# A change to a kernel

A Trainium2 kernel in raw Bass. Each change is traced through the code before it is run; then its result is given, and at the end why.

## The inputs

The reference program's inputs, by name, type and shape:

~~~text
L0_attn_a_inputs_q: float32 [4, 2048, 256]
L0_attn_a_Wq: float32 [256, 256]
L0_attn_a_bq: float32 [256]
L0_attn_a_Wk: float32 [256, 256]
L0_attn_a_bk: float32 [256]
L0_attn_a_Wv: float32 [256, 256]
L0_attn_a_bv: float32 [256]
L0_attn_a_Wo: float32 [256, 256]
L0_attn_a_bo: float32 [256]
L0_attn_b_qw: float32 [256, 256]
L0_attn_b_qb: float32 [256]
L0_attn_b_kw: float32 [256, 256]
L0_attn_b_vw: float32 [256, 256]
L0_attn_b_vb: float32 [256]
L0_attn_b_ow: float32 [256, 256]
L0_attn_b_ob: float32 [256]
L0_attn_b_lna_w: float32 [256]
L0_attn_b_lnb_w: float32 [256]
L0_attn_b_lnc_w: float32 [16]
L0_attn_b_lnd_w: float32 [16]
L0_attn_b_lqw: float32 [16, 16]
L0_attn_b_lqb: float32 [16]
L0_attn_b_lkw: float32 [16, 16]
L0_attn_b_lkb: float32 [16]
L0_attn_b_lvw: float32 [16, 16]
L0_attn_b_lvb: float32 [16]
L0_ffn_Ws1: float32 [256, 128]
L0_ffn_Ws2: float32 [128, 256]
L0_ffn_W1: float32 [8, 256, 128]
L0_ffn_W2: float32 [8, 128, 256]
L0_ffn_Wr: float32 [256, 8]
~~~

## The kernel

This version passes the check below. Parts that the changes do not touch are left out, as marked.

~~~python
from contextlib import ExitStack
import concourse.bass as bass
from concourse import mybir
F32 = mybir.dt.float32
F32R = mybir.dt.float32r
BF16 = mybir.dt.bfloat16
I32 = mybir.dt.int32
ALU = mybir.AluOpType
ACT = mybir.ActivationFunctionType
AX = mybir.AxisListType.X
P = 128
B, S, D = 4, 2048, 256
C = D // P
H, HD = 16, 16
HC = H // C
T = 4
GT = T * P
G = S // GT
NG = B * G
F = 128
NE = 8
KVW = P + HC
LN_EPS = 1e-5
NORM_EPS = 1e-6
# ... lines 25 to 30 stand in the diff
    if isinstance(value, int) and value <= 0:
        return
    eng.wait_ge(sem, value)
def hybrid_kernel(nc, x_in, Wq, bq, Wk, bk, Wv, bv, Wo, bo, qw, qb, kw, vw, vb, ow, ob,
                  lna_w, lnb_w, lnc_w, lnd_w, lqw, lqb, lkw, lkb, lvw, lvb,
                  Ws1, Ws2, W1, W2, Wr, out):
    x_dram = x_in.rearrange("b (g t p) d -> (b g) p t d", t=T, p=P)
    out_dram = out.rearrange("b (g t p) d -> (b g) p t d", t=T, p=P)
    def rows(w):
        return w.rearrange("(c p) n -> p c n", p=P)
    def row(v):
        return v.rearrange("(o n) -> o n", o=1)
    with ExitStack() as ctx:
        def sb(name, shape, dt=F32):
            return ctx.enter_context(nc.sbuf_tensor(name, shape, dt))
        def ps(name):
            return ctx.enter_context(nc.psum_tensor(name, [P, 2, 512], F32))
        def sem(name):
            return ctx.enter_context(nc.semaphore(name))
        x_all = sb("x_all", [P, NG * T, D])
        q_all = sb("q_all", [P, NG * C, GT])
        kv_all = sb("kv_all", [P, B * C, KVW])
# ... lines 53 to 60 stand in the diff
        ws2 = sb("ws2", [P, D])
        wr = sb("wr", [P, C, NE])
        wq_hi, wq_lo = sb("wq_hi", [P, C, D], F32R), sb("wq_lo", [P, C, D], F32R)
        wk_hi, wk_lo = sb("wk_hi", [P, C, D], F32R), sb("wk_lo", [P, C, D], F32R)
        routed_flag = sb("routed_flag", [1, 1], I32)
        wr_tmp = sb("wr_tmp", [P, C * NE])
        wr_max = sb("wr_max", [1, 4])
        ones_f = sb("ones_f", [P, P])
# ... lines 69 to 86 left out
        def part(n):
            a = scratch[:, used[0]:used[0] + n]
            used[0] += n
            assert used[0] <= SCR
            return a
        xn = [part(T * (D + 1)).rearrange("p (t d) -> p t d", t=T) for _ in range(2)]
        k_tok = part(T * D).rearrange("p (t d) -> p t d", t=T)
        exp_kq = part(T * D)
        exp_k = exp_kq.rearrange("p (t d) -> p t d", t=T)
# ... lines 96 to 103 stand in the diff
        o_t = part(C * GT).rearrange("p (c n) -> p c n", c=C)
        y2 = part(T * D).rearrange("p (t d) -> p t d", t=T)
        y3 = part(T * D).rearrange("p (t d) -> p t d", t=T)
        x2t = part(C * GT).rearrange("p (c n) -> p c n", c=C)
        x3t = part(C * GT).rearrange("p (c n) -> p c n", c=C)
        h2, h3 = part(GT), part(GT)
        x_out = part(T * D).rearrange("p (t d) -> p t d", t=T)
        xt_hi, xt_lo = sb("xt_hi", [P, C, GT], F32R), sb("xt_lo", [P, C, GT], F32R)
        PT, PA, PB, PG = ps("PT"), ps("PA"), ps("PB"), ps("PG")
# ... lines 113 to 142 left out
        att, dif, tmpd = [spart(D, SP) for _ in range(3)]
        dsum = spart(8, P)
        att_t = spart(C * SP).rearrange("p (c n) -> p c n", c=C)
        ys = spart(D, SP)
        xs_t = spart(C * SP).rearrange("p (c n) -> p c n", c=C)
        h_s = spart(SP)
# ... lines 149 to 154 stand in the diff
        setup_dve = sem("setup_dve")
        w_split = sem("w_split")
        bias_ready = sem("bias_ready")
        wr_sq, wr_sum, flag_ready = sem("wr_sq"), sem("wr_sum"), sem("flag_ready")
        x_loaded = [sem(f"x_loaded{g}") for g in range(G)]
        bn1, stat1, pow1, rstd1, norm1 = [sem(n) for n in ("bn1", "stat1", "pow1", "rstd1", "norm1")]
        bn2, stat2, pow2, rstd2, norm2 = [sem(n) for n in ("bn2", "stat2", "pow2", "rstd2", "norm2")]
        bn3, stat3, pow3, rstd3, norm3 = [sem(n) for n in ("bn3", "stat3", "pow3", "rstd3", "norm3")]
        t1_mm, t1_hi, t1_lo = sem("t1_mm"), sem("t1_hi"), sem("t1_lo")
        k_mm, k_exp, k_done = sem("k_mm"), sem("k_exp"), sem("k_done")
        q_mm, q_exp, q_done = sem("q_mm"), sem("q_exp"), sem("q_done")
        g_mm, g_copied, gt_mm, gt_copied, kv_mm, kv_step, kv_done = [
            sem(n) for n in ("g_mm", "g_copied", "gt_mm", "gt_copied", "kv_mm", "kv_step", "kv_done")]
        q_copied, o_mm, o_max, o_inv, o_done = [sem(n) for n in ("q_copied", "o_mm", "o_max", "o_inv", "o_done")]
        ot_mm, ot_done, w_mm, w_added = [sem(n) for n in ("ot_mm", "ot_done", "w_mm", "w_added")]
        t2_mm, t2_done, f1_mm, f1_relu, f1_sq, f2_mm, f2_added = [
            sem(n) for n in ("t2_mm", "t2_done", "f1_mm", "f1_relu", "f1_sq", "f2_mm", "f2_added")]
# ... lines 172 to 177 stand in the diff
        c_pool = sem("c_pool")
        (c_wts, c_vecs, c_xs, c_out, c_wt, c_wt_sb, c_blk, c_lt, c_lt_sb, c_stat, c_rstd, c_z, c_zt, c_zt_sb,
         c_qkv, c_qkv_sb, c_klin, c_kn, c_knt, c_kmask, c_qlin, c_var, c_rstd16, c_qn, c_qnt, c_qnt_sb, c_logit,
         c_lg, c_pr, c_prt, c_prt_sb, c_pv, c_outs, c_outt, c_qcur, c_dsum, c_diff, c_att, c_att_t, c_att_t_sb,
         c_proj, c_hid, c_relu, c_sq, c_ffn, c_final) = [sem(f"c_{n}") for n in (
# ... lines 183 to 186 left out
        waits_passed = {"sp": sem("sp_waits_passed"), "act": sem("act_waits_passed"),
                        "dve": sem("dve_waits_passed"), "pool": sem("pool_waits_passed")}
        def ge_apart(eng, name, sem_, value):
            ge(eng, sem_, value)
            if not isinstance(value, int):
                eng.sem_inc(waits_passed[name], 1)
        block = ctx.enter_context(nc.Block())
        def four(pair):
            return pair[:, :, :].rearrange("p b (t d) -> p (b t) d", d=D)
        def x_group(n):
            return x_all[:, bass.ds(n * T, T), :]
        def x_tile(n, t):
            return x_all[:, bass.ds(n * T + t, 1), :]
        def lagged(g, b, back):
            k = b - back
            gj, bj = g + k // B, k % B
            return gj * B + bj, bj * G + gj, bj
        def runs(j):
            return not isinstance(j, int) or 0 <= j < NG
        def routed_ordinal(g, b, second):
            i = g * B + b
            if not isinstance(i, int):
                return i * 2 - 4 + second
            f4, f2 = min(max(i - 3, 0), NG), min(max(i - 1, 0), NG)
            return f4 + f2 + (1 if second and 0 <= i - 3 < NG else 0)
        def per_head(ap, k, p=P):
            return ap.rearrange("p (a h o) -> p a h o", a=k, o=1).to_broadcast([p, k, HC, HD])
        @block.sync
        def _(sp):
# ... lines 216 to 227 stand in the diff
                    n = b * G + g
                    sp.wait_ge(stat1, T * (n - G + 1))
                    sp.dma_start(x_group(n), x_dram[bass.ds(n, 1)].rearrange("o p t d -> p (o t) d")).then_inc(x_loaded[g], 16)
            sp.wait_ge(flag_ready, 1)
            routed = sp.value_load(routed_flag[0:1, 0:1], min_val=0, max_val=1)
            def load_experts(k):
                with sp.If(routed > 0):
                    with sp.Fori(0, NE) as e:
                        sp.wait_ge(r_turn, k * (NE + 1) + e + 1)
                        sp.dma_start(w1e[:, :, :], W1[bass.ds(e, 1)].rearrange("o (c p) f -> p (o c) f", p=P)).then_inc(r_w, 16)
                        sp.dma_start(w2e[:, :], W2[bass.ds(e, 1)].rearrange("o f d -> f (o d)")).then_inc(r_w, 16)
                    ge_apart(sp, "sp", r_turn, (k + 1) * (NE + 1))
            def step(g, b):
                u, n, bu = lagged(g, b, 3)
                if runs(u):
                    load_experts(routed_ordinal(g, b, 0))
                    sp.wait_ge(f4_added, u + 1)
# ... lines 245 to 255 left out
            sp.wait_ge(q_copied, NG)
            for dst, w in zip(raw4, (qw, kw, vw, ow)):
                sp.dma_start(dst, rows(w)).then_inc(c_wts, 16)
            for dst, w in zip(l_rows, (lqw, lkw, lvw)):
                for h in range(HC):
                    sp.dma_start(dst[h * HD:(h + 1) * HD, :], w).then_inc(c_wts, 16)
            with nc.allow_non_contiguous_dma(reason="two short bias vectors, features on partitions"):
                for dst, v in ((qb_col, qb), (vb_col, vb)):
                    sp.dma_start(dst, v.rearrange("(c p) -> p c", p=P)).then_inc(c_vecs, 16)
# ... lines 265 to 269 left out
            for b in range(B):
                sp.dma_start(xs[b * SPT:(b + 1) * SPT, :], x_all[0:SPT, b * G * T, :]).then_inc(c_xs, 16)
            load_experts(2 * NG)
            sp.wait_ge(stored, 16 * NG)
            sp.wait_ge(c_final, 1)
            for b in range(B):
                sp.dma_start(out[b, 0:SPT, :], x_s_out[b * SPT:(b + 1) * SPT, :]).then_inc(c_out, 16)
            sp.wait_ge(c_out, 16 * B)
        @block.gpsimd
        def _(pool):
            def mask(ap, pattern, lower, upper):
                for base, mult, pat in (lower, upper):
                    pool.wait_ge(pool_setup, mask.n)
                    nc.gpsimd.affine_select(out=ap, in_=ap, compare_op=ALU.is_ge, fill=0.0, base=base,
                                            pattern=[[pat, pattern]], channel_multiplier=mult).then_inc(pool_setup, 1)
# ... lines 285 to 291 left out
            nc.gpsimd.memset(ones_f[:, :], 1.0).then_inc(consts, 1)
            nc.gpsimd.memset(ones_row[:, :], 1.0).then_inc(consts, 1)
# ... lines 294 to 297 left out
            def rstd(slot, j, stat, powed, done, normed):
# ... lines 299 to 301 left out
                nc.gpsimd.tensor_scalar(ln_rstd[:, slot, :], var, LN_EPS, None, ALU.add).then_inc(powed, 1)
                pool.wait_ge(powed, 3 * j + 1)
                nc.gpsimd.tensor_tensor(ln_rstd[:, slot, :], ln_rstd[:, slot, :], minus_half[:, 0:T], ALU.pow).then_inc(powed, 1)
                pool.wait_ge(powed, 3 * j + 2)
                nc.gpsimd.tensor_tensor(ln_shift[:, slot, :], mean, ln_rstd[:, slot, :], ALU.mult).then_inc(powed, 1)
                ge_apart(pool, "pool", powed, 3 * j + 3)
# ... lines 308 to 316 stand in the diff
            def copy_q(g, b, ahead):
                i, n, bi = lagged(g, b, -ahead)
                if runs(i):
# ... lines 320 to 325 stand in the diff
                copy_q(g, b, 1)
                i = g * B + b
                if runs(i):
                    rstd(0, i, stat2, pow2, rstd2, norm2)
# ... lines 330 to 340 left out
            def link(ins):
                ins.then_inc(c_pool, 1)
                links[0] += 1
                pool.wait_ge(c_pool, links[0])
# ... lines 345 to 358 left out
        def _(act):
            def normalise(dst, n, slot, j, ready, done):
                ge_apart(act, "act", ready, j + 1)
                for t in range(T):
                    nc.scalar.activation(dst[:, t:t + 1, 0:D], x_tile(n, t), ACT.Identity, scale=ln_rstd[:, slot, t:t + 1],
                                         bias=ln_shift[:, slot, t:t + 1]).then_inc(done, 1)
            def ln1(n, g):
                ge_apart(act, "act", g_mm, n - 1)
                normalise(xn[g % 2], n, 0, n, rstd1, norm1)
            def t1(n, g):
                act.wait_ge(t1_mm, n + 1)
                ge(act, q_mm, n)
                nc.scalar.activation(xt_hi[:, :, :], PT[:, :, :], ACT.Copy).then_inc(t1_hi, 1)
            act.wait_ge(w_loaded, 32)
# ... lines 373 to 383 stand in the diff
                    if g == 0 and not (isinstance(b, int) and b == 0):
                        transposed_g(b - 1)
                    act.wait_ge(q_mm, n + 1)
                    act.wait_ge(k_done, n + 1)
# ... lines 388 to 395 stand in the diff
                nc.scalar.activation(g_t[:, :, :], PG[:, :, 0:D], ACT.Copy).then_inc(gt_copied, 1)
            act.wait_ge(setup_dve, 1)
            pass1(0, False)
            with act.Fori(1, B - 1) as b:
# ... lines 400 to 402 left out
            act.wait_ge(flag_ready, 1)
            routed = act.value_load(routed_flag[0:1, 0:1], min_val=0, max_val=1)
            act.wait_ge(g_mm, NG)
            act.wait_ge(q_done, NG)
            def run_experts(k, n_tok, relu):
                with act.If(routed > 0):
                    act.wait_ge(r_gap_ready, k + 1)
                    nc.scalar.activation(r_gap[:, 1, :], r_gap[:, 0, :], ACT.Exp).then_inc(r_exp, 1)
                    with act.Fori(0, NE) as e:
                        act.wait_ge(r_hid, k * NE + e + 1)
                        nc.scalar.activation(relu, PT[:, 1, 0:n_tok], ACT.Relu).then_inc(r_relu, 1)
            def step(g, b):
                i = g * B + b
                u3 = lagged(g, b, 3)[0]
                if runs(u3):
                    run_experts(routed_ordinal(g, b, 0), GT, h3)
                r = lagged(g, b, 1)[0]
# ... lines 420 to 450 stand in the diff
                for b in range(B):
                    step(g, b)
            for b in range(3):
                step(G, b)
            for i, pair in enumerate((PA, PB, PT, PG)):
                act.wait_ge(c_wt, i + 1)
                nc.scalar.activation(w4t[i], pair[:, :, 0:D], ACT.Copy).then_inc(c_wt_sb, 1)
            for it in range(ITERS):
                act.wait_ge(c_qnt, it + 1)
                nc.scalar.activation(qn_t, PT[:, 1, 0:C * SP].rearrange("p (c n) -> p c n", c=C), ACT.Copy).then_inc(c_qnt_sb, 1)
# ... lines 461 to 463 left out
                nc.scalar.activation(pr_t.rearrange("p (b n) -> p b n", b=2), PG[0:SP, :, :], ACT.Copy).then_inc(c_prt_sb, 1)
            act.wait_ge(c_hid, 1)
            nc.scalar.activation(h_s, PA[:, 1, 0:SP], ACT.Relu).then_inc(c_relu, 1)
            run_experts(2 * NG, SP, h_s)
        @block.vector
        def _(dve):
            links = [0]
            def link(ins):
                ins.then_inc(c_link, 1)
                links[0] += 1
                dve.wait_ge(c_link, links[0])
            def stats(n, slot, j, bn, stat, used):
                ge_apart(dve, "dve", used, j)
                for t in range(T):
                    nc.vector.bn_stats(ln_bn[:, slot, t:t + 1, :], x_tile(n, t)).then_inc(bn, 1)
                for t in range(T):
                    ge_apart(dve, "dve", bn, T * j + t + 1)
                    nc.vector.bn_aggr(ln_mv[:, slot, t:t + 1, :], ln_bn[:, slot, t:t + 1, :]).then_inc(stat, 1)
            def ln1(n, g, b):
                dve.wait_ge(x_loaded[g % G], 16 * (b + g // G + 1))
                stats(n, 0, n, bn1, stat1, rstd1)
            def t1(n, g):
                dve.wait_ge(t1_hi, n + 1)
                ge(dve, q_mm, n)
                nc.vector.tensor_tensor(xt_lo[:, :, :], PT[:, :, :], xt_hi[:, :, :].bitcast(F32),
                                        ALU.subtract).then_inc(t1_lo, 1)
            nc.vector.memset(minus_one[:, :], -1.0).then_inc(setup_dve, 1)
            nc.vector.memset(bias3[:, :], 0.0).then_inc(setup_dve, 1)
            ln1(0, 0, 0)
# ... lines 493 to 499 stand in the diff
            link(nc.vector.tensor_tensor(bias_rows[0:3, :], bias_rows[0:3, :], bpart[0:3, 0, :], ALU.subtract))
            link(nc.vector.tensor_copy(bpart[0:3, 1, :], bias_rows[0:3, :]))
            link(nc.vector.tensor_tensor(bias_rows[0:3, :], bias_rows[0:3, :], bpart[0:3, 1, :], ALU.subtract))
            link(nc.vector.tensor_scalar(bias_rows[0:3, :], bias_rows[0:3, :], ident[0:3, 2:3], None, ALU.mult))
            link(nc.vector.scalar_tensor_tensor(bias_rows[0:3, :], bpart[0:3, 1, :], ident[0:3, 1:2], bias_rows[0:3, :], ALU.mult, ALU.add))
# ... lines 505 to 517 stand in the diff
                    n = b * G + g
                    later_batch = not (isinstance(b, int) and b == 0)
                    if g == 0 and later_batch:
                        copy_g(b - 1)
# ... lines 522 to 536 stand in the diff
                ge(dve, gt_mm, b)
                nc.vector.tensor_copy(g_sb[:, :, :], PG[:, :, 0:D + 1]).then_inc(g_copied, 1)
            def batch_kv(b):
                dve.wait_ge(kv_mm, b + 1)
                for c in range(C):
                    nc.vector.scalar_tensor_tensor(kv_tmp[:, c, :], bv_rows[:, c * P:(c + 1) * P], g_sb[:, c, D:D + 1],
                                                   PG[:, c, D:D + P], ALU.mult, ALU.add).then_inc(kv_step, 1)
                for c in range(C):
                    dve.wait_ge(kv_step, C * b + c + 1)
                    dst = kv_all[:, bass.ds(b * C + c, 1), :]
                    nc.vector.tensor_tensor(dst[:, :, 0:P].rearrange("p o (h e) -> p (o h) e", e=HD),
                                            kv_tmp[:, c, :].rearrange("p (h e) -> p h e", e=HD),
                                            head_mask[:, :].rearrange("p (h o) -> p h o", o=1).to_broadcast([P, HC, HD]),
                                            ALU.mult).then_inc(kv_done, 1)
                    nc.vector.tensor_scalar(dst[:, :, P:KVW].rearrange("p o h -> p (o h)"), head_mask[:, :],
                                            g_sb[:, c, D:D + 1], None, ALU.mult).then_inc(kv_done, 1)
# ... lines 553 to 558 left out
            dve.wait_ge(flag_ready, 1)
            routed = dve.value_load(routed_flag[0:1, 0:1], min_val=0, max_val=1)
            def run_experts(k, p, tiles, x_of, y, h):
                with dve.If(routed > 0):
                    dve.wait_ge(r_logits, k + 1)
                    nc.vector.tensor_copy(r_lg[0:p, 0:tiles, :], PT[0:p, 0, 0:tiles * NE].rearrange("p (t e) -> p t e", e=NE)).then_inc(r_step, 1)
                    ge_apart(dve, "dve", r_step, 4 * k + 1)
                    for t in range(tiles):
                        last = nc.vector.max(r_top[0:p, t, :], r_lg[0:p, t, :])
                    last.then_inc(r_step, 1)
                    dve.wait_ge(r_step, 4 * k + 2)
                    nc.vector.tensor_tensor(r_gap[0:p, 0, 0:tiles], r_top[0:p, 0:tiles, 1], r_top[0:p, 0:tiles, 0],
                                            ALU.subtract).then_inc(r_gap_ready, 1)
                    dve.wait_ge(r_exp, k + 1)
                    nc.vector.tensor_scalar(r_gap[0:p, 2, 0:tiles], r_gap[0:p, 1, 0:tiles], 1.0, None, ALU.add).then_inc(r_step, 1)
                    dve.wait_ge(r_step, 4 * k + 3)
                    nc.vector.tensor_scalar(r_gap[0:p, 3, 0:tiles], r_gap[0:p, 2, 0:tiles], 1.0, None, ALU.is_le).then_inc(r_step, 1)
                    dve.wait_ge(r_step, 4 * k + 4)
                    for t in range(tiles):
                        last = nc.vector.tensor_scalar(probs[0:p, :, t], r_lg[0:p, t, :], r_top[0:p, t, 0:1],
                                                       r_gap[0:p, 3, t:t + 1], ALU.is_ge, ALU.mult)
                    last.then_inc(r_turn, 1)
                    with dve.Fori(0, NE) as e:
                        dve.wait_ge(r_relu, k * NE + e + 1)
                        nc.vector.tensor_tensor(h, h, h, ALU.mult).then_inc(r_sq, 1)
                        dve.wait_ge(r_y, k * NE + e + 1)
                        dve.wait_ge(r_turn, k * (NE + 1) + e + 1)
                        for t in range(tiles):
                            x = x_of(t)
                            last = nc.vector.scalar_tensor_tensor(x, y[0:p, t:t + 1, :], probs[0:p, bass.ds(e, 1), t], x,
                                                                  ALU.mult, ALU.add)
                        last.then_inc(r_turn, 1)
                    ge_apart(dve, "dve", r_turn, (k + 1) * (NE + 1))
            dve.wait_ge(norm1, T * NG)
            dve.wait_ge(g_mm, NG)
            def step(g, b):
                i, n, _ = lagged(g, b, 0)
                r, nr, _ = lagged(g, b, 1)
                u, nu, _ = lagged(g, b, 2)
                v, nv, bv_ = lagged(g, b, 3)
                if runs(i):
# ... lines 600 to 607 left out
                    dve.wait_ge(o_inv, i + 1)
                    ge(dve, ot_mm, i)
                    for k0, nb, reg in regions:
                        nc.vector.tensor_tensor(o_tok[:, k0:k0 + nb, :].rearrange("p k (h e) -> p k h e", e=HD),
# ... lines 612 to 617 stand in the diff
                    nc.vector.tensor_tensor(x_out, four(PB), x_group(nv), ALU.add).then_inc(f4_added, 1)
                    ge_apart(dve, "dve", f4_added, v + 1)
                    run_experts(routed_ordinal(g, b, 0), P, T, lambda t: x_out[:, t:t + 1, :], four(PB), h3)
                if runs(r):
                    dve.wait_ge(f1_relu, r + 1)
# ... lines 623 to 641 stand in the diff
                for b in range(B):
                    step(g, b)
            for b in range(3):
                step(G, b)
# ... lines 646 to 659 left out
            def layernorm16(dst, w, k):
# ... lines 661 to 664 left out
                nc.vector.reduce_sum(st16[2], heads(sq16), AX).then_inc(c_var, 1)
# ... lines 666 to 670 left out
            for rows16, blk in zip(l_rows, l_blk):
                nc.vector.tensor_tensor(blk.rearrange("p (h e) -> p h e", e=HD),
                                        rows16.rearrange("p (o e) -> p o e", o=1).to_broadcast([P, HC, HD]),
                                        head_mask[:, :].rearrange("p (h o) -> p h o", o=1).to_broadcast([P, HC, HD]),
                                        ALU.mult).then_inc(c_blk, 1)
# ... lines 676 to 706 left out
            for it in range(ITERS):
# ... lines 708 to 724 left out
                if it < ITERS - 1:
                    dve.wait_ge(c_outt, it + 1)
                    nc.vector.tensor_tensor(qcur_t, PB[:, 1, 0:C * SP].rearrange("p (c n) -> p c n", c=C), qcur_t, ALU.add).then_inc(c_qcur, 1)
                if it == 1:
                    link(nc.vector.tensor_tensor(dif, outs[1], outs[0], ALU.subtract))
                    nc.vector.tensor_reduce(dsum[0:SP, 0:1], dif, AX, ALU.add, apply_absolute_value=True).then_inc(c_dsum, 1)
# ... lines 731 to 736 left out
            nc.vector.scalar_tensor_tensor(att, outs[2], dsum[0:SP, 4:5], tmpd, ALU.mult, ALU.add).then_inc(c_att, 1)
            dve.wait_ge(c_att_t, 1)
            nc.vector.tensor_copy(att_t, PT[:, 1, 0:C * SP].rearrange("p (c n) -> p c n", c=C)).then_inc(c_att_t_sb, 1)
# ... lines 740 to 745 left out
            nc.vector.tensor_copy(xs_t, PT[:, 0, 0:C * SP].rearrange("p (c n) -> p c n", c=C)).then_inc(c_zt_sb, 1)
            dve.wait_ge(c_relu, 1)
            nc.vector.tensor_tensor(h_s, h_s, h_s, ALU.mult).then_inc(c_sq, 1)
# ... lines 749 to 753 left out
        def _(pe):
            mm = nc.tensor.matmul
            def t1(n, g):
                pe.wait_ge(norm1, T * (n + 1))
                ge(pe, t1_lo, n)
                for c in range(C):
# ... lines 760 to 770 stand in the diff
            def k_product(n, g):
                pe.wait_ge(t1_lo, n + 1)
                ge(pe, k_done, n)
                for t in range(T):
                    dst = four(PB)[:, t, :]
                    mm(dst, ones_row[:, 0:P], bias3[:, D:2 * D], start=True, stop=False)
# ... lines 777 to 806 left out
            def kv_product(b):
                pe.wait_ge(gt_copied, b + 1)
                for c in range(C):
                    for i in range(C):
                        last = mm(PG[:, c, D:D + P], g_t[:, i, c * P:(c + 1) * P], wv[:, i, c * P:(c + 1) * P],
                                  start=(i == 0), stop=(i == C - 1))
                last.then_inc(kv_mm, 1)
            def pass1(b, last):
                for g in range(G):
                    n = b * G + g
                    later_batch = g == 0 and not (isinstance(b, int) and b == 0)
                    k_product(n, g)
# ... lines 819 to 829 stand in the diff
                pass1(b, False)
            pass1(B - 1, True)
            g_transposes(B - 1)
            kv_product(B - 1)
            pe.wait_ge(flag_ready, 1)
            routed = pe.value_load(routed_flag[0:1, 0:1], min_val=0, max_val=1)
            def run_experts(k, p, tiles, xt, y, h, free):
                with pe.If(routed > 0):
                    for s, v in free:
                        ge(pe, s, v)
                    for t in range(tiles):
                        for c in range(C):
                            last = mm(PT[0:p, 0, t * NE:(t + 1) * NE], xt[:, c, t * P:t * P + p], wr[:, c, :],
                                      start=(c == 0), stop=(c == C - 1))
                    last.then_inc(r_logits, 1)
                    with pe.Fori(0, NE) as e:
                        pe.wait_ge(r_w, 32 * (k * NE + e + 1))
                        for c in range(C):
                            last = mm(PT[:, 1, 0:tiles * p], w1e[:, c, :], xt[:, c, :], start=(c == 0), stop=(c == C - 1))
                        last.then_inc(r_hid, 1)
                        pe.wait_ge(r_sq, k * NE + e + 1)
                        for t in range(tiles):
                            last = mm(y[0:p, t, :], h[:, t * P:t * P + p], w2e[:, :], start=True, stop=True)
                        last.then_inc(r_y, 1)
                    pe.wait_ge(r_turn, (k + 1) * (NE + 1))
            pe.wait_ge(kv_done, 2 * C * B)
            pe.wait_ge(q_done, NG)
            pe.wait_ge(k_done, NG)
            def transposes(dst, src, done):
                for c in range(C):
# ... lines 860 to 893 stand in the diff
                    pe.wait_ge(norm2, T * (r + 1))
                    ge(pe, t3_done, i - 2)
                    if runs(i):
                        pe.wait_ge(o_done, 3 * i + 1)
                    transposes(PT, y2, t2_mm)
                if runs(i):
                    pe.wait_ge(o_done, 3 * (i + 1))
                    ge(pe, f2_added, i - 1)
                    for c in range(C):
                        for t in range(T):
# ... lines 904 to 936 stand in the diff
                for b in range(B):
                    step(g, b)
            for b in range(3):
                step(G, b)
# ... lines 941 to 945 left out
            pe.wait_ge(f4_added, NG)
# ... lines 947 to 958 left out
            special_transposes(PT[:, 0, C * SP:2 * C * SP], zb).then_inc(c_zt, 1)
# ... lines 960 to 1038 left out
~~~

## The check

Each version is built for the chip and then run in the instruction-level simulator with its race detector on. The run must end, and the outputs must be finite and agree with the reference within bounds. A version can fail by a data race, a semaphore race, a deadlock, NaN or inf, wrong values, a read of memory that it has not written, or a refusal by the build. The simulator fills memory that was never written with NaN and refuses most reads of bytes that still belong to an earlier tile.

## Change 1, to the kernel above

~~~diff
--- before.py
+++ after.py
@@ -25,6 +25,7 @@
 SPT = 16
 SP = B * SPT
 ITERS = 3
+WR_COL = 480
 THRESH, FACTOR = 0.01, 0.1
 WR_NORM2_BOUND = (16.0 / (2.0 * D ** 0.5)) ** 2
 def ge(eng, sem, value):
@@ -53,8 +54,8 @@
         ident = sb("ident", [P, P])
         head_mask = sb("head_mask", [P, HC])
         ones_row = sb("ones_row", [P, GT], BF16)
-        bias3 = sb("bias3", [P, 4 * D], BF16)
-        bv_rows = sb("bv_rows", [P, D])
+        bias3 = sb("bias3", [P, 2 * D], BF16)
+        bv_rows, bo_rows, ob_rows = [sb(n, [P, D]) for n in ("bv_rows", "bo_rows", "ob_rows")]
         wv = sb("wv", [P, C, D])
         wo = sb("wo", [P, C, D])
         ws1 = sb("ws1", [P, C, F])
@@ -96,8 +97,8 @@
         exp_q = exp_kq.rearrange("p (c n) -> p c n", c=C)
         wq_raw = part(C * D).rearrange("p (c n) -> p c n", c=C)
         wk_raw = part(C * D).rearrange("p (c n) -> p c n", c=C)
-        bias_rows = part(4 * D)
-        bpart = part(4 * D).bitcast(BF16).rearrange("p (k n) -> p k n", k=2)
+        bias_rows = part(2 * D)
+        bpart = part(2 * D).bitcast(BF16).rearrange("p (k n) -> p k n", k=2)
         used[0] = 0
         q_cur = [part(C * GT).rearrange("p (c n) -> p c n", c=C) for _ in range(2)]
         o_tok = part(T * D).rearrange("p (k n) -> p k n", k=T * C)
@@ -149,6 +150,7 @@
         x_s_out = spart(D, SP)
         w_loaded = sem("w_loaded")
         w2_loaded = sem("w2_loaded")
+        wr_loaded = sem("wr_loaded")
         bias_loaded = sem("bias_loaded")
         consts = sem("consts")
         pool_setup = sem("pool_setup")
@@ -172,6 +174,7 @@
         t3_mm, t3_done, f3_mm, f3_relu, f3_sq, f4_mm, f4_added = [
             sem(n) for n in ("t3_mm", "t3_done", "f3_mm", "f3_relu", "f3_sq", "f4_mm", "f4_added")]
         stored = sem("stored")
+        bo_added, ob_added = sem("bo_added"), sem("ob_added")
         r_logits, r_step, r_gap_ready, r_exp, r_turn, r_w, r_hid, r_relu, r_sq, r_y = [
             sem(n) for n in ("r_logits", "r_step", "r_gap_ready", "r_exp", "r_turn", "r_w", "r_hid", "r_relu", "r_sq", "r_y")]
         c_link = sem("c_link")
@@ -216,12 +219,14 @@
             sp.dma_start(x_all[:, 0:T, :], x_dram[0]).then_inc(x_loaded[0], 16)
             for dst, w in ((wq_raw, Wq), (wk_raw, Wk)):
                 sp.dma_start(dst, rows(w)).then_inc(w_loaded, 16)
-            for i, v in enumerate((bq, bk, bo, ob)):
+            for i, v in enumerate((bq, bk)):
                 sp.dma_start(bias_rows[0:3, i * D:(i + 1) * D], row(v).to_broadcast([3, D])).then_inc(bias_loaded, 16)
+            sp.dma_start(wr[:, :, :], rows(Wr)).then_inc(wr_loaded, 16)
             for g in range(1, G):
                 sp.dma_start(x_all[:, g * T:(g + 1) * T, :], x_dram[g]).then_inc(x_loaded[g], 16)
-            for dst, w in ((wr[:, :, :], rows(Wr)), (wv[:, :, :], rows(Wv)), (wo[:, :, :], rows(Wo)),
-                           (ws1[:, :, :], rows(Ws1)), (ws2[:, :], Ws2), (bv_rows[:, :], row(bv).to_broadcast([P, D]))):
+            for dst, w in ((wv[:, :, :], rows(Wv)), (wo[:, :, :], rows(Wo)),
+                           (ws1[:, :, :], rows(Ws1)), (ws2[:, :], Ws2), (bv_rows[:, :], row(bv).to_broadcast([P, D])),
+                           (bo_rows[:, :], row(bo).to_broadcast([P, D])), (ob_rows[:, :], row(ob).to_broadcast([P, D]))):
                 sp.dma_start(dst, w).then_inc(w2_loaded, 16)
             with sp.Fori(1, B) as b:
                 for g in range(G):
@@ -308,9 +313,18 @@
                 nc.gpsimd.tensor_scalar(ln_shift[:, slot, :], ln_shift[:, slot, :], -1.0, None, ALU.mult).then_inc(done, 1)
             def ln1(n):
                 rstd(0, n, stat1, pow1, rstd1, norm1)
+            def add_row(n, rows_, done):
+                nc.gpsimd.tensor_tensor(x_group(n), x_group(n), rows_[:, :].rearrange("p (o d) -> p o d", o=1).to_broadcast([P, T, D]),
+                                        ALU.add).then_inc(done, 1)
+            def add_bo(n):
+                ge_apart(pool, "pool", norm1, T * (n + 1))
+                add_row(n, bo_rows, bo_added)
             ln1(0)
+            pool.wait_ge(w2_loaded, 16 * 7)
             with pool.Fori(1, NG) as n:
                 ln1(n)
+                add_bo(n - 1)
+            add_bo(NG - 1)
             pool.wait_ge(g_mm, NG)
             pool.wait_ge(q_done, NG)
             pool.wait_ge(norm1, T * NG)
@@ -320,6 +334,10 @@
                     ge(pool, o_mm, i - 1)
                     nc.gpsimd.tensor_copy(q_cur[bi % 2], q_all[:, bass.ds(n * C, C), :]).then_inc(q_copied, 1)
             def step(g, b):
+                r, nr, _ = lagged(g, b, 1)
+                if runs(r):
+                    ge_apart(pool, "pool", norm2, T * (r + 1))
+                    add_row(nr, ob_rows, ob_added)
                 u = lagged(g, b, 2)[0]
                 if runs(u):
                     rstd(1, u, stat3, pow3, rstd3, norm3)
@@ -373,11 +391,12 @@
             for hi, raw in ((wq_hi, wq_raw), (wk_hi, wk_raw)):
                 nc.scalar.activation(hi[:, :, :], raw, ACT.Copy).then_inc(w_split, 1)
             ln1(0, 0)
-            ln1(1, 1)
             t1(0, 0)
             def pass1(b, last):
                 for g in range(G):
                     n = b * G + g
+                    if not (last and g == G - 1):
+                        ln1(n + 1, g + 1)
                     act.wait_ge(k_mm, n + 1)
                     ge(act, q_done, n)
                     nc.scalar.activation(exp_k, four(PB), ACT.Exp, bias=minus_one[:, 0:1]).then_inc(k_exp, 1)
@@ -388,8 +407,6 @@
                     nc.scalar.activation(exp_q, PA[:, :, :], ACT.Exp, bias=minus_one[:, 0:1]).then_inc(q_exp, 1)
                     if not (last and g == G - 1):
                         t1(n + 1, g + 1)
-                    if not (last and g >= G - 2):
-                        ln1(n + 2, g + 2)
             def transposed_g(b):
                 act.wait_ge(gt_mm, b + 1)
                 ge(act, kv_mm, b)
@@ -420,31 +437,32 @@
                 if runs(r):
                     act.wait_ge(t2_mm, r + 1)
                     ge(act, f1_mm, r)
-                    nc.scalar.activation(x2t, PT[:, :, :], ACT.Copy).then_inc(t2_done, 1)
+                    for c in range(C):
+                        nc.scalar.activation(x2t[:, c, :], PT[:, c, :], ACT.Copy).then_inc(t2_done, 1)
                 if runs(i):
                     act.wait_ge(ot_mm, i + 1)
                     ge(act, w_mm, i)
                     nc.scalar.activation(o_t, PG[:, :, :], ACT.Copy).then_inc(ot_done, 1)
                 u, nu, _ = lagged(g, b, 2)
-                if runs(u):
-                    ge(act, t3_mm, u)
-                    normalise(y3, nu, 1, u, rstd3, norm3)
                 if runs(r):
                     act.wait_ge(f1_mm, r + 1)
                     ge(act, f2_mm, r)
                     nc.scalar.activation(h2, PA[:, 0, :], ACT.Relu).then_inc(f1_relu, 1)
                 if runs(u):
+                    ge(act, t3_mm, u)
+                    normalise(y3, nu, 1, u, rstd3, norm3)
                     act.wait_ge(t3_mm, u + 1)
                     ge(act, f3_mm, u)
                     nc.scalar.activation(x3t, PT[:, :, :], ACT.Copy).then_inc(t3_done, 1)
+                if runs(r):
+                    run_experts(routed_ordinal(g, b, 1), GT, h2)
+                if runs(u):
                     act.wait_ge(f3_mm, u + 1)
                     ge(act, f4_mm, u)
                     nc.scalar.activation(h3, PA[:, 1, :], ACT.Relu).then_inc(f3_relu, 1)
                 if runs(i):
                     ge(act, t2_mm, i)
                     normalise(y2, lagged(g, b, 0)[1], 0, i, rstd2, norm2)
-                if runs(r):
-                    run_experts(routed_ordinal(g, b, 1), GT, h2)
             for b in range(B):
                 step(0, b)
             with act.Fori(1, G) as g:
@@ -493,7 +511,7 @@
             for i, (lo, hi, raw) in enumerate(((wq_lo, wq_hi, wq_raw), (wk_lo, wk_hi, wk_raw))):
                 dve.wait_ge(w_split, i + 1)
                 nc.vector.tensor_tensor(lo[:, :, :], raw, hi[:, :, :].bitcast(F32), ALU.subtract).then_inc(setup_dve, 1)
-            dve.wait_ge(bias_loaded, 64)
+            dve.wait_ge(bias_loaded, 32)
             dve.wait_ge(consts, 5)
             link(nc.vector.tensor_scalar(bias_rows[0:3, 0:2 * D], bias_rows[0:3, 0:2 * D], 1.0, None, ALU.add))
             link(nc.vector.tensor_copy(bpart[0:3, 0, :], bias_rows[0:3, :]))
@@ -505,13 +523,9 @@
             nc.vector.scalar_tensor_tensor(bias3[0:3, :], bpart[0:3, 0, :], ident[0:3, 0:1], bias_rows[0:3, :],
                                            ALU.mult, ALU.add).then_inc(bias_ready, 1)
             ln1(1, 1, 0)
-            dve.wait_ge(w2_loaded, 96)
+            dve.wait_ge(wr_loaded, 16)
             nc.vector.tensor_tensor(wr_tmp[:, :], wr[:, :, :].rearrange("p c e -> p (c e)"),
                                     wr[:, :, :].rearrange("p c e -> p (c e)"), ALU.mult).then_inc(wr_sq, 1)
-            dve.wait_ge(wr_sum, 1)
-            link(nc.vector.reduce_max(wr_max[0:1, 0:1], PG[0:1, 0, 0:NE], AX))
-            link(nc.vector.tensor_scalar(wr_max[0:1, 1:2], wr_max[0:1, 0:1], WR_NORM2_BOUND, None, ALU.is_lt))
-            nc.vector.tensor_scalar(routed_flag[0:1, 0:1], wr_max[0:1, 1:2], -1.0, 1.0, ALU.mult, ALU.add).then_inc(flag_ready, 1)
             t1(0, 0)
             def pass1(b, last):
                 for g in range(G):
@@ -522,15 +536,22 @@
                     dve.wait_ge(k_exp, n + 1)
                     ge(dve, g_mm, n)
                     nc.vector.scalar_tensor_tensor(k_tok, exp_k, 1.0, four(PB), ALU.min, ALU.max).then_inc(k_done, 1)
+                    if not (last and g >= G - 2):
+                        ln1(n + 2, g + 2, b)
+                    if g == 0 and later_batch:
+                        batch_kv(b - 1)
                     dve.wait_ge(q_exp, n + 1)
                     nc.vector.scalar_tensor_tensor(q_all[:, bass.ds(n * C, C), :], exp_q, 1.0, PA[:, :, :],
                                                    ALU.min, ALU.max).then_inc(q_done, 1)
                     if not (last and g == G - 1):
                         t1(n + 1, g + 1)
-                    if g == 0 and later_batch:
-                        batch_kv(b - 1)
-                    if not (last and g >= G - 2):
-                        ln1(n + 2, g + 2, b)
+                    if not later_batch and g == 0:
+                        column_norms()
+            def column_norms():
+                dve.wait_ge(wr_sum, 1)
+                link(nc.vector.reduce_max(wr_max[0:1, 0:1], PG[0:1, 1, WR_COL:WR_COL + NE], AX))
+                link(nc.vector.tensor_scalar(wr_max[0:1, 1:2], wr_max[0:1, 0:1], WR_NORM2_BOUND, None, ALU.is_lt))
+                nc.vector.tensor_scalar(routed_flag[0:1, 0:1], wr_max[0:1, 1:2], -1.0, 1.0, ALU.mult, ALU.add).then_inc(flag_ready, 1)
             def copy_g(b):
                 dve.wait_ge(g_mm, (b + 1) * G)
                 ge(dve, kv_done, 2 * C * b)
@@ -612,6 +633,8 @@
                                                 reg.rearrange("p (k w) -> p k w", w=KVW)[:, :, 0:P].rearrange("p k (h e) -> p k h e", e=HD),
                                                 norm_inv[:, k0:k0 + nb, :].unsqueeze(3).to_broadcast([P, nb, HC, HD]),
                                                 ALU.mult).then_inc(o_done, 1)
+                if runs(u):
+                    stats(nu, 1, u, bn3, stat3, rstd3)
                 if runs(v):
                     dve.wait_ge(f4_mm, v + 1)
                     ge(dve, stored, 16 * v)
@@ -623,19 +646,19 @@
                     nc.vector.tensor_tensor(h2, h2, h2, ALU.mult).then_inc(f1_sq, 1)
                 if runs(i):
                     dve.wait_ge(w_mm, i + 1)
+                    dve.wait_ge(bo_added, NG)
                     nc.vector.tensor_tensor(x_group(n), four(PB), x_group(n), ALU.add).then_inc(w_added, 1)
                     dve.wait_ge(w_added, i + 1)
                     stats(n, 0, i, bn2, stat2, rstd2)
+                if runs(r):
+                    dve.wait_ge(f2_mm, r + 1)
+                    dve.wait_ge(ob_added, r + 1)
+                    nc.vector.tensor_tensor(x_group(nr), four(PG), x_group(nr), ALU.add).then_inc(f2_added, 1)
+                    ge_apart(dve, "dve", f2_added, r + 1)
+                    run_experts(routed_ordinal(g, b, 1), P, T, lambda t: x_tile(nr, t), four(PG), h2)
                 if runs(u):
                     dve.wait_ge(f3_relu, u + 1)
                     nc.vector.tensor_tensor(h3, h3, h3, ALU.mult).then_inc(f3_sq, 1)
-                if runs(r):
-                    dve.wait_ge(f2_mm, r + 1)
-                    dve.wait_ge(norm2, T * (r + 1))
-                    nc.vector.tensor_tensor(x_group(nr), four(PG), x_group(nr), ALU.add).then_inc(f2_added, 1)
-                    ge_apart(dve, "dve", f2_added, r + 1)
-                    run_experts(routed_ordinal(g, b, 1), P, T, lambda t: x_tile(nr, t), four(PG), h2)
-                    stats(nr, 1, r, bn3, stat3, rstd3)
             for b in range(B):
                 step(0, b)
             with dve.Fori(1, G) as g:
@@ -760,11 +783,12 @@
                     for t in range(T):
                         last = nc.tensor.transpose(PT[:, c, t * P:(t + 1) * P], xn[g % 2][:, t, c * P:(c + 1) * P], ident[:, :])
                 last.then_inc(t1_mm, 1)
+            def column_norms():
+                pe.wait_ge(wr_sq, 1)
+                for c in range(C):
+                    last = mm(PG[0:P, 1, WR_COL:WR_COL + NE], ones_f[:, :], wr_tmp[:, c * NE:(c + 1) * NE], start=(c == 0), stop=(c == C - 1))
+                last.then_inc(wr_sum, 1)
             pe.wait_ge(consts, 5)
-            pe.wait_ge(wr_sq, 1)
-            for c in range(C):
-                last = mm(PG[0:P, 0, 0:NE], ones_f[:, :], wr_tmp[:, c * NE:(c + 1) * NE], start=(c == 0), stop=(c == C - 1))
-            last.then_inc(wr_sum, 1)
             t1(0, 0)
             pe.wait_ge(setup_dve, 4)
             pe.wait_ge(bias_ready, 1)
@@ -819,11 +843,14 @@
                     if later_batch:
                         g_transposes(b - 1)
                     q_product(n, g)
+                    if later_batch:
+                        kv_product(b - 1)
                     if not (last and g == G - 1):
                         t1(n + 1, g + 1)
-                    if later_batch:
-                        kv_product(b - 1)
+                    if g == 0 and later_batch:
                         pe.wait_ge(kv_done, 2 * C * b)
+                    elif g == 0:
+                        column_norms()
                     g_product(n, g)
             pass1(0, False)
             with pe.Fori(1, B - 1) as b:
@@ -860,34 +887,33 @@
                     for t in range(T):
                         last = nc.tensor.transpose(dst[:, c, t * P:(t + 1) * P], src[:, t, c * P:(c + 1) * P], ident[:, :])
                 last.then_inc(done, 1)
-            def hidden(dst, xt, done):
+            def hidden(dst, xt, done, copied, before, each):
                 for c in range(C):
+                    if c == 0 or each:
+                        pe.wait_ge(copied, before + c + 1)
                     last = mm(dst, ws1[:, c, :], xt[:, c, :], start=(c == 0), stop=(c == C - 1))
                 last.then_inc(done, 1)
-            def down(pair, h, done, bias):
+            def down(pair, h, done):
                 for t in range(T):
-                    dst = four(pair)[:, t, :]
-                    if bias is not None:
-                        mm(dst, ones_row[:, 0:P], bias, start=True, stop=False)
-                    last = mm(dst, h[:, t * P:(t + 1) * P], ws2[:, :], start=(bias is None), stop=True)
+                    last = mm(four(pair)[:, t, :], h[:, t * P:(t + 1) * P], ws2[:, :], start=True, stop=True)
                 last.then_inc(done, 1)
             def step(g, b):
                 i, r, u, v = (lagged(g, b, back)[0] for back in range(4))
                 if runs(i):
                     pe.wait_ge(q_copied, i + 1)
                     ge(pe, f1_relu, i - 1)
-                    ge(pe, f3_relu, i - 2)
                     ge(pe, t3_done, i - 2)
-                    for t in range(T):
-                        for c in range(C):
-                            k = t * C + c
-                            dst = PA[:, k // 3, (k % 3) * KVW:(k % 3 + 1) * KVW] if k < 6 else PT[:, 0, (k - 6) * KVW:(k - 5) * KVW]
-                            last = mm(dst, q_cur[b % 2][:, c, t * P:(t + 1) * P], kv_all[:, b * C + c, :], start=True, stop=True)
+                    for k in (0, 1, 2, 6, 7, 3, 4, 5):
+                        t, c = k // C, k % C
+                        if k == 3:
+                            ge(pe, f3_relu, i - 2)
+                        dst = PA[:, k // 3, (k % 3) * KVW:(k % 3 + 1) * KVW] if k < 6 else PT[:, 0, (k - 6) * KVW:(k - 5) * KVW]
+                        last = mm(dst, q_cur[b % 2][:, c, t * P:(t + 1) * P], kv_all[:, b * C + c, :], start=True, stop=True)
                     last.then_inc(o_mm, 1)
                 if runs(v):
                     pe.wait_ge(f3_sq, v + 1)
                     ge(pe, w_added, min(i, NG) if isinstance(i, int) else i)
-                    down(PB, h3, f4_mm, None)
+                    down(PB, h3, f4_mm)
                     run_experts(routed_ordinal(g, b, 0), P, T, x3t, four(PB), h3,
                                 [(f4_added, v + 1), (t3_done, v + 1)] + ([(o_done, 3 * (i + 1))] if runs(i) else []))
                 if runs(r):
@@ -904,33 +930,30 @@
                             last = nc.tensor.transpose(PG[:, c, t * P:(t + 1) * P], o_tok[:, t * C + c, :], ident[:, :])
                     last.then_inc(ot_mm, 1)
                 if runs(r):
-                    pe.wait_ge(t2_done, r + 1)
-                    hidden(PA[:, 0, :], x2t, f1_mm)
-                if runs(u):
-                    pe.wait_ge(norm3, T * (u + 1))
-                    if runs(r):
-                        pe.wait_ge(t2_done, r + 1)
-                    transposes(PT, y3, t3_mm)
+                    hidden(PA[:, 0, :], x2t, f1_mm, t2_done, C * r, 1)
                 if runs(i):
                     pe.wait_ge(ot_done, i + 1)
                     ge(pe, f4_added, i - 2)
                     for t in range(T):
                         dst = four(PB)[:, t, :]
-                        mm(dst, ones_row[:, 0:P], bias3[:, 2 * D:3 * D], start=True, stop=False)
                         for c in range(C):
-                            last = mm(dst, o_t[:, c, t * P:(t + 1) * P], wo[:, c, :], start=False, stop=(c == C - 1))
+                            last = mm(dst, o_t[:, c, t * P:(t + 1) * P], wo[:, c, :], start=(c == 0), stop=(c == C - 1))
                     last.then_inc(w_mm, 1)
                 if runs(u):
-                    pe.wait_ge(t3_done, u + 1)
-                    hidden(PA[:, 1, :], x3t, f3_mm)
+                    pe.wait_ge(norm3, T * (u + 1))
+                    if runs(r):
+                        pe.wait_ge(t2_done, C * (r + 1))
+                    transposes(PT, y3, t3_mm)
                 if runs(r):
                     pe.wait_ge(f1_sq, r + 1)
                     if runs(i):
                         pe.wait_ge(ot_done, i + 1)
                     ge(pe, f2_added, r)
-                    down(PG, h2, f2_mm, bias3[:, 3 * D:4 * D])
+                    down(PG, h2, f2_mm)
                     run_experts(routed_ordinal(g, b, 1), P, T, x2t, four(PG), h2,
-                                [(f2_added, r + 1)] + ([(t3_done, u + 1)] if runs(u) else [(t2_done, r + 1)]))
+                                [(f2_added, r + 1)] + ([(t3_done, u + 1)] if runs(u) else [(t2_done, C * (r + 1))]))
+                if runs(u):
+                    hidden(PA[:, 1, :], x3t, f3_mm, t3_done, u, 0)
             for b in range(B):
                 step(0, b)
             with pe.Fori(1, G) as g:
~~~

### Trace

1. Hunks in order.
 - `WR_COL = 480` is new. `bias3`, `bias_rows` and `bpart` shrink from 4D to 2D. `bo_rows` and `ob_rows` [P, D] are new. Semaphores `wr_loaded`, `bo_added` and `ob_added` are new.
 - SP: the `Wr` load moves to `wr_loaded`. `w2_loaded` now counts seven transfers.
 - Pool: `add_row` adds bo and ob into `x_all`.
 - ACT: `ln1(n+1)` moves to the head of each pass1 trip. `t2_done` counts per c. Relu and normalise order changes, and the second experts block moves before `f3_relu`.
 - DVE: the norm check moves into pass1 trip 0 and reads `PG[0:1, 1, 480:488]`. `batch_kv` and `ln1` move earlier. `stats` for slot 1 moves one step later. Waits on `bo_added` and `ob_added` appear.
 - PE: `column_norms` moves before `g_product(0,0)` and writes PG bank 1. kv, hidden, down and the o products are reordered, and bias matmuls are dropped.

2. Bias shapes. `part(2 * D)` is 512 fp32, or 1024 bf16, viewed as k=2, n=512. `bias_rows[0:3, 0:2 * D]` is 512 wide, so the shapes agree. Two loads give 32 for `bias_loaded`, matching `wait_ge(bias_loaded, 32)`. The remaining visible reader is `bias3[:, D:2 * D]`, which is in range. `bias3` saves 1 KiB and the rows add 2 KiB; the SBUF total cannot be formed.

3. Who orders wv, wo, ws1, ws2 and bv_rows now that DVE's wait for 96 is gone? Pool has `pool.wait_ge(w2_loaded, 16 * 7)` before `ln1(1)`, and seven loads give 112. rstd1 reaches 2 only after it. ACT's normalise of group 1 needs rstd1 ≥ 2, and PE's t1(1,1) needs `norm1` ≥ 8. The first `kv_product` and `batch_kv` come in batch 1, so the chain covers them. `wr` is read after `wr_loaded` 16.

4. bo add. Pool waits `norm1, T * (n + 1)`, so ACT has finished reading group n, and DVE's stats preceded rstd1. The operands are SBUF fp32, legal for Pool. DVE's residual waits `bo_added, NG` = 16; the loop adds 15 and the tail adds 1. The SP loads of x precede the stats, so no load overwrites the sum.

5. ob add. At i=1, r=0: Pool waits `norm2` ≥ 4, ACT's last work of step 0, which needs rstd2 from Pool step 0. There is no cycle. DVE waits `ob_added, r + 1` before adding PG, which also covers the dropped `norm2` wait. At i=NG, r=15, the count is 16.

6. pass1 on ACT. Trip n calls `ln1(n+1)`, waiting `g_mm` ≥ n, so `g_product(n-1)` has released the xn buffer of that parity. Trip 0 waits for nothing; trip 5 needs 5; trip 15 skips. rstd1 for n+1 needs DVE stats issued in trip n-1. No cycle.

7. DVE's `batch_kv(b-1)` now precedes `wait_ge(q_exp, n+1)`. PE runs g_transposes, q_product, then kv_product, and kv_product needs only `gt_copied`. ACT does `transposed_g` before waiting `q_mm`. q_product depends on earlier q work, not on this trip's `q_exp`. It progresses.

8. `column_norms` on PE in trip 0: `mm(PG[0:P, 1, WR_COL:WR_COL + NE], ...)` then `last.then_inc(wr_sum, 1)`. Next in program order is `g_product(n, g)`, which accumulates G in both banks of PG; `copy_g` reads `PG[:, :, 0:D + 1]`. Its body is left out. Columns 480:488 are disjoint from 0:257, and the norm group is closed before G's first start, so values survive.

9. Is DVE's read ordered with those writes? DVE does `wait_ge(wr_sum, 1)` and `reduce_max(... PG[0:1, 1, WR_COL:WR_COL + NE])`. Its read is on partition 0, quadrant 0, bank 1, the same bank and quadrant as `g_product`. In the old text this read came before DVE's t1(0,0), and `k_product` waits `t1_lo, n + 1`, so PE was held until the read was over. Now the read follows q_done(0) and t1(1,1). `k_done` 1, `q_done` 1 and `t1_lo` 2 are all raised before it, so a wait on any of them does not cover it. After the read DVE raises `c_link` and finally `flag_ready`; PE's printed wait on `flag_ready` is after pass1. DVE's next `k_done` needs k_product(1), behind g_product(0) on PE, so g_product(0) cannot wait on that without deadlock. No printed line orders the two.

10. Does a disjoint column excuse it? The Trainium skill's PSUM page says collisions go by bank and 32-partition quadrant, even for disjoint columns, and that a semaphore must guard the bank. PE moves straight from the norm matmuls to g_product while DVE still has t1's subtraction and then the reduction. Overlap is readily possible.

11. Main pass. PE at i=2: k 0,1,2 write PA bank 0 after `f1_relu` ≥ 1; k 6,7 write PT bank 0 after `t3_done`; k 3 to 5 wait `f3_relu`. hidden waits `t2_done` 2r+1 then 2r+2, matching two increments per r. The second experts block reuses PT after `t3_done, u + 1`, or `t2_done` 2(r+1) when u does not run. ACT, DVE and PE all place the second experts block before the f3 work, so the orders match.

12. Moved stats for u in step i read x of group i-2. The previous step ended its write with `ge_apart(dve, "dve", f2_added, r + 1)`, and experts end on `r_turn`, so the read is ordered. The w product with `start=(c == 0)` and down with start and stop true each finish before the next t in the bank, so the bits are sound.

13. Weighing. Arithmetic, counts and queue orders close. What stands is the DVE read of PG bank 1 against PE's first G matmuls, with nothing printed ordering them. The forecast is a race reported as a PSUM bank conflict in the first trip of pass1. Doubt remains over whether the detector looks at banks or bytes, and over the unseen body of g_product.

Verdict before the run: it fails with a data race (chance of passing: 35 in 100).

### Result

The version failed with a data race.

~~~text
PsumBankConflict: PSUM bank conflict (core 0): DVE READ(PG) and the earlier PE WRITE(PG) both use PSUM bank 7, partitions 0-31, and nothing orders them: the earlier instruction is PE instruction #68 and engine DVE is only synchronized with PE instructions through #60.
Prior Instruction I-5532 :  PE Matmult out=[dt.float32@PG_set+512:[[1024, 128], [1, 257]]] in=[dt.float32@scratch_set+771:[[10240, 128], [1, 257]], dt.float32@scratch_set+2952:[[10240, 128], [1, 128]]] start_tensor_calc=False stop_tensor_calc=False tile_size=(128, 128) tile_position=(0, 0)  update:S[g_mm]++1
Current Instruction I-2635 : DVE TensorReduce wait:S[wr_sum]>=1 out=[dt.float32@wr_max_set:[[4, 1], [1, 1]]] in=[dt.float32@PG_set+992:[[1024, 1], [1, 8]]] op=AluOpType.max axis=AxisListType.X  update:S[c_link]++1
~~~

## Trying a fix

Steps 8 to 10 found this fault. The current instruction is DVE's `reduce_max` at `PG_set+992` (bank 1, column 480); the earlier one is PE #68, a 257-column `g_product` matmul at `PG_set+512`. DVE is synchronized only through PE #60. `flag_ready`, raised after the reduction, can hold PE before `g_product`.

~~~diff
--- before.py
+++ after.py
@@ -852,4 +852,5 @@
                     elif g == 0:
                         column_norms()
+                        pe.wait_ge(flag_ready, 1)
                     g_product(n, g)
             pass1(0, False)
~~~

`flag_ready` follows the `reduce_max` through two `c_link` waits, so the first G matmul comes after the read. The new risk is a deadlock, but DVE needs only `q_exp` 1, `t1_hi` 2 and `wr_sum` 1, and PE has issued `q_product(0)`, `t1(1, 1)` and the norm matmuls by then. The count of one is raised once. What weighs against a pass is the reordered main pass, whose faults the early stop may have hidden. Chance of passing: 82 in 100.

The patched version passed the check.

The pass confirms that the wait leaves no fault the check reports; the patched version was not run on a chip. It cures the fault. It also holds the first `g_product` behind the rest of what DVE does before `flag_ready` in trip 0: `ln1(2, 2, 0)`, the q step, `t1(1, 1)` and, after the reduction, two small operations. A semaphore raised by the reduction itself would leave those two out. "DVE needs only `q_exp` 1, `t1_hi` 2 and `wr_sum` 1" is incomplete: trip 0 also waits on `k_exp`, `x_loaded[2]`, `rstd1` and `q_mm`. That these are reached without PE passing its new wait rests in part on the left-out lines of `q_product` and `rstd`; the patched run, which ended, bears it out.

## Why change 1 failed

The deciding rule comes from the message and the Trainium skill's PSUM page: two engines must be ordered per bank and quadrant, whatever the columns. By that page an overlap on a chip raises `PSUM_COLLISION` and mostly gives the reader wrong data, here the value behind `routed_flag`. Before the change, DVE's read preceded its `t1(0, 0)`, and `k_product` waits `t1_lo`, which held PE back.

The trace in hindsight. The forecast of the trace was right. Step 9 decided it by finding that nothing holds PE behind the read, and step 10 by rejecting disjoint columns as an excuse. Step 11 is false in one place: "PE at i=2: ... k 3 to 5 wait `f3_relu`", and likewise "after `t3_done`". Both values are i-2 = 0, and `ge` returns without a wait; the first real wait is at i=3. Steps 7, 8 and 9 leaned on the left-out bodies of `q_product` and `g_product`. The message shows the 257-column write in bank 1 of PG and that the checker judges by bank and partitions, which settles both doubts of step 13. No second fault showed: the patched version passed, reordered main pass included.

To carry over. When a PSUM read is moved past waits that used to hold the matmul engine back, look for a semaphore, or a chain of them, from the reader to the next matmul in that bank and quadrant, even when the columns are disjoint.
